# A change to a kernel

A Trainium2 kernel in raw Bass. Each change is traced through the code before it is run; then its result is given, and at the end why.

## The inputs

From the reference program:

~~~python
kernel_name = 'mk_decoder_postln_d4_seqx_r4_2c54ce'
~~~

The reference program's inputs, by name, type and shape:

~~~text
x: float32 [8, 256, 256]
ctx_1024: float32 [8, 120, 256]
fside_SxS2_0: float32 [256, 120]
mask_BxSxS2_ik1: int32 [8, 256, 120]
mask_BxS2_if0: int32 [8, 120]
L0_attn_Wq: float32 [256, 256]
L0_attn_bq: float32 [256]
L0_attn_Wk: float32 [256, 256]
L0_attn_bk: float32 [256]
L0_attn_Wv: float32 [256, 256]
L0_attn_bv: float32 [256]
L0_attn_Wo: float32 [256, 256]
L0_attn_bo: float32 [256]
L0_xattn_Wq: float32 [256, 256]
L0_xattn_bq: float32 [256]
L0_xattn_Wk: float32 [256, 256]
L0_xattn_bk: float32 [256]
L0_xattn_Wv: float32 [256, 256]
L0_xattn_bv: float32 [256]
L0_ffn_Wg: float32 [256, 8]
L0_ffn_W_in: float32 [8, 256, 1024]
L0_ffn_W_out: float32 [8, 512, 256]
L1_attn_w_lqkv: float32 [128, 384]
L1_attn_b_lqkv: float32 [384]
L1_attn_w_gqkv: float32 [128, 384]
L1_attn_b_gqkv: float32 [384]
L1_attn_w_comp: float32 [1024, 256]
L1_attn_b_comp: float32 [256]
L1_attn_w_lproj: float32 [128, 128]
L1_attn_b_lproj: float32 [128]
L1_attn_w_gproj: float32 [128, 128]
L1_attn_b_gproj: float32 [128]
L1_attn_w_gate: float32 [256, 2]
L1_attn_b_gate: float32 [2]
L1_xattn_WQ: float32 [16, 256, 16]
L1_xattn_WK: float32 [16, 256, 16]
L1_xattn_WV: float32 [16, 256, 16]
L1_xattn_WO: float32 [256, 256]
L1_ffn_weight: float32 [256, 256]
L1_ffn_bias: float32 [256]
L2_attn_proj_w: float32 [256, 768]
L2_attn_proj_b: float32 [768]
L2_attn_filter_time: float32 [2, 1, 512, 256]
L2_xattn_Wq: float32 [256, 256]
L2_xattn_bq: float32 [256]
L2_xattn_Wk: float32 [256, 256]
L2_xattn_bk: float32 [256]
L2_xattn_Wv: float32 [256, 256]
L2_xattn_bv: float32 [256]
L2_xattn_random_weights: float32 [256, 256]
L2_xattn_random_bias: float32 [256]
L2_ffn_router_W: float32 [256, 15]
L2_ffn_router_b: float32 [15]
L2_ffn_sW1: float32 [256, 256]
L2_ffn_sb1: float32 [256]
L2_ffn_sW2: float32 [256, 256]
L2_ffn_sb2: float32 [256]
L2_ffn_eW1: float32 [15, 256, 256]
L2_ffn_eb1: float32 [15, 256]
L2_ffn_eW2: float32 [15, 256, 256]
L2_ffn_eb2: float32 [15, 256]
L3_attn_Wq: float32 [256, 256]
L3_attn_bq: float32 [256]
L3_attn_Wk: float32 [256, 256]
L3_attn_bk: float32 [256]
L3_attn_Wv: float32 [256, 2048]
L3_attn_bv: float32 [2048]
L3_attn_gamma: float32 [256]
L3_attn_beta: float32 [256]
L3_xattn_Wq: float32 [256, 256]
L3_xattn_Wk: float32 [256, 256]
L3_xattn_Wv: float32 [256, 256]
L3_xattn_gq: float32 [16]
L3_xattn_bq: float32 [16]
L3_xattn_gk: float32 [16]
L3_xattn_bk: float32 [16]
L3_xattn_Wp: float32 [256, 256]
L3_xattn_bp: float32 [256]
L3_ffn_wqkv: float32 [2, 256, 1536]
L3_ffn_q_scale: float32 [2, 64]
L3_ffn_k_scale: float32 [2, 64]
L3_ffn_wo: float32 [2, 512, 256]
L3_ffn_ln_g: float32 [2, 256]
L3_ffn_ln_b: float32 [2, 256]
L3_ffn_w1: float32 [2, 256, 1364]
L3_ffn_b1: float32 [2, 1364]
L3_ffn_w2: float32 [2, 682, 256]
L3_ffn_b2: float32 [2, 256]
~~~

## The kernel

This version passes the check below. Parts that the changes do not touch are left out, as marked.

~~~python
from contextlib import ExitStack, contextmanager
import numpy as np
import concourse.bass as bass
from concourse import mybir
F32 = mybir.dt.float32
BF16 = mybir.dt.bfloat16
I32 = mybir.dt.int32
U32 = mybir.dt.uint32
ALU = mybir.AluOpType
ACT = mybir.ActivationFunctionType
AX = mybir.AxisListType
P = 128
B, L, D = 8, 256, 256
LC = 120
T = B * L
TILES = T // P
GROUP = 2 * L
GROUPS = T // GROUP
GT = GROUP // P
GC = 2 * LC
KT = D // P
# ... lines 22 to 26 left out
    S = Names()
    S.x_copied = sem("x_copied")
    S.qk_done = sem("qk_done")
    S.q_stored = sem("q_stored")
    S.k_stored = sem("k_stored")
    S.v_done = sem("v_done")
    S.v_stored = sem("v_stored")
    S.scores_done = sem("scores_done")
    S.max_done = sem("max_done")
    S.probs_done = sem("probs_done")
    S.probsT_done = sem("probsT_done")
    S.probsT_stored = sem("probsT_stored")
    S.out_done = sem("out_done")
    S.out_stored = sem("out_stored")
    S.oT_done = sem("oT_done")
    S.oT_stored = sem("oT_stored")
    S.y_done = sem("y_done")
    S.residual_done = sem("residual_done")
    S.var_done = sem("var_done")
    S.rstd_done = sem("rstd_done")
    S.norm_done = sem("norm_done")
    S.xT_done = sem("xT_done")
    S.vector_step = sem("vector_step")
    S.scalar_step = sem("scalar_step")
    S.pool_step = sem("pool_step")
    S.aux_done = sem("aux_done")
    S.aux_stored = sem("aux_stored")
    S.hid_done = sem("hid_done")
    S.hid_stored = sem("hid_stored")
    S.outT_stored = sem("outT_stored")
    S.out_turned = sem("out_turned")
    S.k_normed = sem("k_normed")
    S.x_normed = sem("x_normed")
    S.x_in_used = sem("x_in_used")
    S.x_tok_stored = sem("x_tok_stored")
    S.pair0_stored = sem("pair0_stored")
    S.pair1_stored = sem("pair1_stored")
    S.side_added = sem("side_added")
    S.xT_stored = sem("xT_stored")
    S.back0_stored = sem("back0_stored")
    S.back1_stored = sem("back1_stored")
    S.q_done = sem("q_done")
    S.k_done = sem("k_done")
    S.q_squared = sem("q_squared")
    S.k_squared = sem("k_squared")
    S.q_summed = sem("q_summed")
    S.k_summed = sem("k_summed")
    S.rq_done = sem("rq_done")
    S.rk_done = sem("rk_done")
    S.q_rotated = sem("q_rotated")
    S.k_straight = sem("k_straight")
    S.q_turned = sem("q_turned")
    S.k_turned = sem("k_turned")
    S.stats_done = sem("stats_done")
    S.mean_done = sem("mean_done")
    S.y_added = sem("y_added")
    S.gk_done = sem("gk_done")
    S.gk_stored = sem("gk_stored")
    S.gv_done = sem("gv_done")
    S.gv_stored = sem("gv_stored")
    S.cg_done = sem("cg_done")
    S.cg_stored = sem("cg_stored")
    S.sums_done = sem("sums_done")
    S.table_done = sem("table_done")
    S.slot_done = sem("slot_done")
    S.hot_done = sem("hot_done")
    S.share_done = sem("share_done")
    S.shareT_done = sem("shareT_done")
    S.shareT_stored = sem("shareT_stored")
    S.row_turned = sem("row_turned")
    S.row_stored = sem("row_stored")
    S.inner_done = sem("inner_done")
    S.inner_stored = sem("inner_stored")
    S.back_summed = sem("back_summed")
    S.blank_done = sem("blank_done")
    S.pre_stats = sem("pre_stats")
    S.pre_mean = sem("pre_mean")
    S.pre_var = sem("pre_var")
    S.pre_rstd = sem("pre_rstd")
    S.pre_normed = sem("pre_normed")
    S.mu_done = sem("mu_done")
    S.xc_stored = sem("xc_stored")
    S.sq_stored = sem("sq_stored")
    S.spread_done = sem("spread_done")
    S.root_done = sem("root_done")
    S.inverse_done = sem("inverse_done")
    S.xc_scaled = sem("xc_scaled")
    S.xn_stored = sem("xn_stored")
    S.gelu_done = sem("gelu_done")
    S.bias_added = sem("bias_added")
    S.k_rounded = sem("k_rounded")
    S.gate_stored = sem("gate_stored")
    S.zeros_done = sem("zeros_done")
    S.gate_done = sem("gate_done")
    return S, [S.x_copied, S.gate_done], 93
SPEC = {
    0: [("wq", 2, 256), ("wk", 2, 256), ("wv", 2, 256), ("wo", 2, 256), ("bq", 1, 2), ("bk", 1, 2),
        ("bv", 1, 256), ("bo", 1, 256)],
    1: [("wq", 2, 256), ("wk", 2, 256), ("wv", 2, 256), ("bq", 1, 2), ("bk", 1, 2), ("bv", 1, 256)],
    2: [("w_in", 16, 1024), ("w_out", 32, 256), ("wg", 2, 8)],
    3: [("lq", 1, 128), ("lk", 1, 128), ("lv", 1, 128), ("gq", 1, 128), ("gk", 1, 128), ("gv", 1, 128),
# ... lines 128 to 144 left out
HIGH = 24592
PLACE = {0: 0, 1: HIGH, 2: 0, 3: HIGH, 4: 0, 5: HIGH, 6: 0, 7: HIGH, 8: 0, 9: 17984, 10: 0, 11: 4096}
WEIGHT_WORDS = 28208
WORK_WORDS = 14544
def words(stage):
    return sum(tiles * cols for _, tiles, cols in SPEC[stage])
def weights_of(K, stage):
    at, out = PLACE[stage], {}
    assert at + words(stage) <= WEIGHT_WORDS, (stage, at + words(stage))
    for name, tiles, cols in SPEC[stage]:
        view = K.weights[:, at:at + tiles * cols].rearrange("p (k c) -> p k c", k=tiles)
# ... lines 156 to 160 left out
        self.K, self.at = K, 0
# ... lines 162 to 165 left out
        view = self.K.work[:, self.at:self.at + size]
# ... lines 167 to 177 left out
def turn(nc, K):
    with nc.Block(no_gpsimd_drain=True) as block:
        yield block
    new_turn(nc, K)
def start_weights(sp, K, stage):
    at = PLACE[stage]
    sp.dma_start(K.weights[:, at:at + words(stage)], K.packed[stage]).then_inc(K.weights_loaded, 16)
def weights_are_in(engine, K, stage):
    engine.wait_ge(K.weights_loaded, 16 * (K.stages.index(stage) + 1))
def follow_weights(sp, K, stage):
    weights_are_in(sp, K, stage)
    if K.stages.index(stage) + 1 < len(K.stages):
        start_weights(sp, K, K.stages[K.stages.index(stage) + 1])
def load_weights(nc, K, stage, first=lambda sp: None):
    with turn(nc, K) as block:
        @block.sync
        def _(sp):
            first(sp)
            follow_weights(sp, K, stage)
def mm(nc, out, pairs):
    for i, (lhsT, rhs) in enumerate(pairs):
        ins = nc.tensor.matmul(out, lhsT, rhs, start=(i == 0), stop=(i == len(pairs) - 1))
    return ins
class Chain:
    def __init__(self, engine, semaphore, done=0):
        self.engine, self.semaphore, self.done = engine, semaphore, done
# ... lines 204 to 209 left out
def copy_half(nc, copy, K, xs, g, k):
    copy(xs[:, k, :], K.x_feat[:, k, bass.ds(g * GROUP, GROUP)]).then_inc(K.S.x_copied, 1)
def tail_buffers(K, A, xn=None):
    t = Names()
    t.r = A(GT, D)
    t.xn = A(GT, D) if xn is None else xn
    t.stats = A(GT, 6)
    t.mv = A(GT, 2)
    t.rstd = A(GT)
    return t
def tail_vector(nc, v, K, t, g, y=None, residual=None, whole=None, before=0, round=0, bank=0):
    S = K.S
# ... lines 222 to 231 left out
def add_x(nc, v, K, t, g, y, p, round=0):
    v.wait_ge(K.S.y_done, GT * round + 2 * p + 2)
    nc.vector.tensor_tensor(t.r[:, 2 * p:2 * p + 2, :], y(p), K.x_tok[:, bass.ds(g * GT + 2 * p, 2), :], ALU.add
                            ).then_inc(K.S.residual_done, 2)
def pair_statistics(nc, v, K, t, p, before):
    S = K.S
# ... lines 238 to 245 left out
def normalise_tiles(nc, v, K, t, g, round=0, bank=0):
    S = K.S
# ... lines 248 to 256 left out
    late = Names()
    def vector(v):
        if make_r:
            make_r(v, g)
        for p in range(GT // 2):
            pair_statistics(nc, v, K, t, p, 0)
        normalise_tiles(nc, v, K, t, g, 0, bank)
# ... lines 264 to 266 left out
    late.vector, late.stored = vector, stored
    late.pool = lambda p: tail_pool(nc, p, K, t)
    late.tensor = lambda pe: tail_tensor(nc, pe, K, t, bank=bank)
    late.scalar = lambda a: tail_scalar(nc, a, K, t, g, bank=bank)
    late.sync = lambda sp: load(sp, g)
    late.used = lambda v: v.wait_ge(K.S.norm_done, TAIL_STEPS)
    return late
def run_late(nc, K, t, body, bank, make_r=None, load=lambda sp, g: None):
# ... lines 275 to 282 left out
        def _(sp):
            last.sync(sp)
        @block.gpsimd
        def _(p):
            last.pool(p)
        @block.tensor
        def _(pe):
            last.tensor(pe)
        @block.scalar
        def _(a):
            last.scalar(a)
        @block.vector
        def _(v):
            last.vector(v)
def tail_pool(nc, pool, K, t, round=0):
# ... lines 298 to 302 left out
def tail_tensor(nc, pe, K, t, before=0, bank=0):
# ... lines 304 to 306 left out
def turn_pair(nc, K, x, p, bank=0):
# ... lines 308 to 323 left out
LAG = 3
# ... lines 325 to 452 left out
def tail_buffers2(A):
    t = Names()
    t.stats, t.mv, t.rstd = A(2, 2, 6), A(2, 2, 2), A(2, 2)
    return t
# ... lines 457 to 468 left out
def batch_power(nc, p, K, t, b):
    n = b % 2
    p.wait_ge(K.S.var_done, b + 1)
    nc.gpsimd.tensor_tensor(t.rstd[:, n, :], t.rstd[:, n, :], K.minus_half[:, 0:2], ALU.pow).then_inc(K.S.rstd_done, 1)
def batch_normalise(nc, v, K, t, b):
    v.wait_ge(K.S.rstd_done, b + 1)
    for i in range(2):
        x = K.x_tok[:, 2 * b + i, :]
        ins = nc.vector.tensor_scalar(x, x, t.mv[:, b % 2, i, 0:1], t.rstd[:, b % 2, i:i + 1], ALU.subtract, ALU.mult)
    ins.then_inc(K.S.x_normed, 1)
def batch_turn(nc, pe, K, b, bank):
    pe.wait_ge(K.S.x_normed, b + 1)
    for k in range(KT):
        for i in range(2):
            ins = nc.tensor.transpose(K.bank[bank][:, (2 * k + i) * P:(2 * k + i + 1) * P],
                                      K.x_tok[:, 2 * b + i, k * P:(k + 1) * P], K.ident[:])
    ins.then_inc(K.S.xT_done, 1)
def batch_store(copy, eng, K, b, bank):
    eng.wait_ge(K.S.xT_done, b + 1)
    copy(K.x_feat[:, :, b * L:(b + 1) * L], K.bank[bank][:, :].rearrange("p (k t) -> p k t", k=KT)
         ).then_inc(K.S.xT_stored, 1)
def at_step(t, every, count):
    return t // every if t >= 0 and t % every == 0 and t // every < count else None
def heads_out(nc, K, A, weight, X, Z, least=None):
    S = K.S
    c = Names()
    H, HD, QUADS = 16, 16, 4
# ... lines 496 to 524 left out
    def turn_x(pe, b):
        batch_turn(nc, pe, K, b, Z)
# ... lines 527 to 556 left out
    def residual(v, b):
        x2 = K.x_tok[:, 2 * b:2 * b + 2, :]
        v.wait_ge(S.y_done, b + 1)
        nc.vector.tensor_tensor(x2, x2, K.bank[Z][:, :].rearrange("p (i d) -> p i d", i=2), ALU.add
                                ).then_inc(S.residual_done, 1)
        batch_statistics(nc, v, K, tail, b)
# ... lines 563 to 570 left out
def linear_attention(nc, K):
    W, S, A = weights_of(K, 0), K.S, Arena(K)
    H, HD = 16, 16
# ... lines 574 to 791 left out
    def residual(i):
        v.wait_ge(S.y_done, 2 * i + 2)
        v.wait_ge(S.gate_done, gates + i + 1)
        nc.vector.tensor_tensor(t.r[:, 2 * i:2 * i + 2, :], y(i).rearrange("p (i d) -> p i d", i=2),
                                t.r[:, 2 * i:2 * i + 2, :], ALU.add).then_inc(S.residual_done, 2)
# ... lines 797 to 806 left out
    def project(pe, w, b, keys):
        x, width = (K.ctx_feat[:, :, b * LC:(b + 1) * LC], LC) if keys else (K.x_feat[:, :, b * L:(b + 1) * L], L)
        for m in range(KT):
            ins = mm(nc, K.bank[c.KEYS if keys else c.Q][:, m * width:(m + 1) * width],
                     [(w[:, k, m * P:(m + 1) * P], x[:, k, :]) for k in range(KT)])
        ins.then_inc(S.k_done if keys else S.q_done, 1)
# ... lines 813 to 842 left out
    def turn_x(pe, b):
        if b:
            pe.wait_ge(S.xT_stored, b)
        batch_turn(nc, pe, K, b, c.X)
# ... lines 847 to 902 left out
        def _(sp):
            sp.dma_start(mask, K.mask.rearrange("(i p) k -> p i k", p=P)).then_inc(K.mask_loaded, 16)
            follow_weights(sp, K, 1)
# ... lines 906 to 1000 left out
def mixture_top2(nc, K):
    W, S, A = weights_of(K, 2), K.S, Arena(K)
    E, TOP, HT, ROW, SETS = 8, 2, 4, 258, 3
# ... lines 1004 to 1006 left out
    ALL = TOP * TILES * E
    PARTS = [(e, first, n) for e in range(E) for first, n in ((0, 3), (3, EACH - 3))]
    GROUPED, RING = len(PARTS), 4
# ... lines 1010 to 1298 left out
def local_global_attention(nc, K):
    W, S, A = weights_of(K, 3), K.S, Arena(K)
    H, HD = 8, 16
# ... lines 1302 to 1331 left out
        def _(sp):
            follow_weights(sp, K, 3)
# ... lines 1334 to 1359 left out
    with turn(nc, K) as block:
        @block.sync
        def _(sp):
            fill = K.rows_in.rearrange("(n p) c -> p n c", p=P)
            for k in range(KT):
                sp.dma_start(fill[:, :, k * P:(k + 1) * P], K.ident[:].unsqueeze(1).broadcast_to([P, 62, P])
                             ).then_inc(K.rows_cleared, 16)
            sp.dma_start(fill[:, :, D:D + 2], K.blank[:].unsqueeze(1).broadcast_to([P, 62, 2])
                         ).then_inc(K.rows_cleared, 16)
        @block.gpsimd
        def _(p):
            for b in range(B):
                batch_power(nc, p, K, tail, b)
        @block.tensor
        def _(pe):
# ... lines 1375 to 1440 left out
            def products(u):
# ... lines 1442 to 1450 left out
                for i in range(1 if b is None else 2):
                    for s, h in enumerate(heads(u)):
                        rows = slice(32 * (h % 4), 32 * (h % 4) + 32)
# ... lines 1454 to 1496 left out
            def turn_x(b):
                pe.wait_ge(S.cg_stored, min(b // 2 + 2, GROUPS))
                if b:
                    pe.wait_ge(S.xT_stored, b)
                batch_turn(nc, pe, K, b, YX)
# ... lines 1502 to 1529 left out
        def _(a):
# ... lines 1531 to 1584 left out
            def gates(g):
# ... lines 1586 to 1611 left out
        def _(v):
# ... lines 1613 to 1646 left out
            def normalise(n):
                tiles = 1 if batch_of_unit(2 * n) is None else 2
                e, half = divmod(n, 2)
# ... lines 1650 to 1693 left out
            def residual(b):
                for n in range(2):
                    for c in range(2):
                        x = K.x_tok[:, 2 * b + n, c * P:(c + 1) * P]
                        i = 2 * (b % 2) + n
                        ins = nc.vector.scalar_tensor_tensor(out=x, in0=both[:, b % 2, n, c * P:(c + 1) * P],
                                                             scalar=gate[:, i, c:c + 1], in1=x, op0=ALU.mult, op1=ALU.add)
                ins.then_inc(S.residual_done, 1)
# ... lines 1702 to 1729 left out
def side_attention(nc, K):
    W, S, A = weights_of(K, 4), K.S, Arena(K)
    H, HD = 16, 16
    QUADS, LEAD, RING = 4, 4, 4
    UNITS = B * QUADS
    BACK = LEAD + 5
# ... lines 1736 to 1741 left out
    with turn(nc, K) as block:
        @block.sync
        def _(sp):
            follow_weights(sp, K, 4)
        @block.gpsimd
        def _(p):
            def subtract(u):
                p.wait_ge(S.max_done, u + 1)
                rows = probs[:, u % RING, :, :, :, :].rearrange("p r i s k -> p (r i s) k")
# ... lines 1751 to 1761 left out
        def _(pe):
            def project(b, keys):
# ... lines 1764 to 1777 left out
            def scores(u):
# ... lines 1779 to 1784 left out
                for i in range(2):
                    for r in range(2):
                        rows = slice(32 * (2 * (n % 2) + r), 32 * (2 * (n % 2) + r) + 32)
# ... lines 1788 to 1835 left out
        def _(a):
# ... lines 1837 to 1842 left out
            def exps(u):
                a.wait_ge(S.hid_stored, u + 1)
                rows = probs[:, u % RING, :, :, :, :].rearrange("p r i s k -> p (r i s k)")
# ... lines 1846 to 1922 left out
def quantised_linear(nc, K):
# ... lines 1924 to 1932 left out
        def _(sp):
            follow_weights(sp, K, 5)
# ... lines 1935 to 1950 left out
        def _(p):
            p.wait_ge(S.max_done, 1)
            nc.gpsimd.partition_all_reduce(peaks, peak, P, bass.bass_isa.ReduceOp.max).then_inc(S.aux_done, 1)
    with nc.Fori(0, GROUPS) as g:
        with turn(nc, K) as block:
            @block.gpsimd
            def _(p):
                tail_pool(nc, p, K, t)
            @block.tensor
            def _(pe):
                pe.wait_ge(S.x_copied, 1)
                for i in range(GT):
                    mm(nc, K.bank[2 + i // 2][:, (i % 2) * D:(i % 2 + 1) * D],
                       [(x16[:, k, i * P:(i + 1) * P], w16[:, k, :]) for k in range(KT)]).then_inc(S.y_done, 1)
                tail_tensor(nc, pe, K, t)
            @block.scalar
            def _(a):
                tail_scalar(nc, a, K, t, g)
            @block.vector
            def _(v):
                then = Chain(v, S.vector_step)
                round_to_e4m3(nc, then, x16, K.x_feat[:, :, bass.ds(g * GROUP, GROUP)], scale[:, 0:1], tmp, power
                              ).then_inc(S.x_copied, 1)
                def residual():
                    for i in range(GT // 2):
                        v.wait_ge(S.y_done, 2 * i + 2)
                        then(nc.vector.scalar_tensor_tensor(
                            out=y16[:, 2 * i:2 * i + 2, :], in0=K.bank[2 + i][:, :].rearrange("p (i d) -> p i d", i=2),
                            scalar=out_scale, in1=W["bias"].broadcast_to([P, 2, D]), op0=ALU.mult, op1=ALU.add))
                        nc.vector.tensor_tensor(t.r[:, 2 * i:2 * i + 2, :], y16[:, 2 * i:2 * i + 2, :],
                                                K.x_tok[:, bass.ds(g * GT + 2 * i, 2), :], ALU.add
                                                ).then_inc(S.residual_done, 2)
                tail_vector(nc, v, K, t, g, whole=residual)
def dft_matrices():
    n, k = np.arange(L)[:, None], np.arange(L)[None, :]
    angle = np.pi * ((2 * k + 1) * n % (4 * L)) / (2 * L)
    forward = np.concatenate([np.cos(angle), -np.sin(angle)], axis=1)
# ... lines 1988 to 2095 stand in the diff
    W, S, A = weights_of(K, 7), K.S, Arena(K)
    quarter, biases = A(1), A(2, KT)
    turns, whole = A(2, KT, L + LC), A(2, KT, L + LC)
    turned, folded = A(2, KT, D), A(2, KT, D)
    scored = lambda b: K.bank[c.SCORES][:, 0:2 * LC].rearrange("p (i k) -> p i k", i=2)
    c = one_head(nc, K, A, W, scored)
    STEPS = B + 5
    queries, keys = slice(0, L), slice(L, L + LC)
    with turn(nc, K) as block:
        @block.sync
        def _(sp):
            follow_weights(sp, K, 7)
        @block.gpsimd
        def _(p):
            nc.gpsimd.memset(quarter, float(np.pi / 2)).then_inc(S.pool_step, 1)
            for t in range(STEPS):
                if (b := at_step(t - 2, 1, B)) is not None:
                    batch_power(nc, p, K, c.tail, b)
        @block.tensor
        def _(pe):
            weights_are_in(pe, K, 7)
            for n, w in enumerate((W["wq"], W["wk"])):
# ... lines 2118 to 2127 left out
            for n in range(2):
                pe.wait_ge(S.aux_stored, n + 1)
# ... lines 2130 to 2133 left out
            pe.wait_ge(S.hid_stored, 3)
            for t in range(STEPS):
                if (b := at_step(t, 1, B)) is not None:
                    if b:
                        pe.wait_ge(S.q_turned, 2 * b)
                    c.project(pe, folded[:, 1, :, :], b, True)
# ... lines 2140 to 2235 left out
def mixture_top3(nc, K):
    W, S, A = weights_of(K, 8), K.S, Arena(K)
    E, TOP, ROW = 15, 3, 258
    ALL = TOP * TILES * E
    TILED = (TOP * T - E) // P + E
    RING, ROWS, SETS, REGS = 4, 8, 6, 8
# ... lines 2242 to 2252 left out
    tail = tail_buffers2(A)
# ... lines 2254 to 2256 left out
    experts, edges, tiles = A(E), A(TILES), A(TILED)
# ... lines 2258 to 2262 left out
    used, first, ends, ones = A(E), A(E), A(E), A(E)
    place, slot = A(TOP, TILES), A(TOP, TILES, dt=U32)
    reach, owner, table = A(E, TILES), A(TILED), A(TILED, dt=I32)
# ... lines 2266 to 2270 left out
    half = 2 * TILES * E
    CHUNKS = 4
    assert words(9) % CHUNKS == 0
    with turn(nc, K) as block:
# ... lines 2275 to 2318 left out
        def _(p):
# ... lines 2320 to 2351 left out
            for j in range(TILED):
                r = j % RING
                p.wait_ge(S.out_stored, j + 1)
                to = xt[:, j % ROWS, D + 1:D + 2].bitcast(U32)
# ... lines 2356 to 2494 left out
        def _(v):
# ... lines 2496 to 2529 left out
            sides = ((slice(0, 2), half, 0), (slice(2, 3), ALL - half, 1))
# ... lines 2531 to 2566 left out
            for b in range(B):
                x2 = K.x_tok[:, 2 * b:2 * b + 2, :]
# ... lines 2569 to 2588 left out
            def add_back(b):
                x2 = K.x_tok[:, 2 * b:2 * b + 2, :]
# ... lines 2591 to 2600 left out
def grouped_attention(nc, K):
    W, S, A = weights_of(K, 9), K.S, Arena(K)
    H, HD = 8, 32
    PAIRS, LEAD = 4, 6
    UNITS, QUADS = B * PAIRS, B * PAIRS // 2
    BACK = LEAD + 12
    STEPS = PAIRS * (B - 1) + BACK + 3
    TB, X, Y = (4, 5), 6, 7
    qT, kT, xs = A(2, KT, L), A(2, KT, L), A(2, KT, L)
# ... lines 2610 to 2615 left out
    tail = tail_buffers2(A)
# ... lines 2617 to 2640 left out
        def _(p):
            for t in range(STEPS):
                if (b := at_step(t - BACK, PAIRS, B)) is not None:
                    batch_power(nc, p, K, tail, b)
                if (b := at_step(t, PAIRS, B)) is not None:
                    p.wait_ge(S.pre_var, b + 1)
                    nc.gpsimd.tensor_tensor(pre.rstd[:, b % 2, :], pre.rstd[:, b % 2, :], K.minus_half[:, 0:2], ALU.pow
                                            ).then_inc(S.pre_rstd, 1)
# ... lines 2649 to 2661 left out
            def project(kind, w, b):
                take(kind, b)
                for m in range(KT):
                    ins = mm(nc, K.bank[Y][:, m * L:(m + 1) * L],
                             [(w[:, k, m * P:(m + 1) * P], xs[:, b % 2, k, :]) for k in range(KT)])
                ins.then_inc(S.aux_done, 1)
# ... lines 2668 to 2878 left out
            def residual(b):
                x = K.x_tok[:, 2 * b:2 * b + 2, :]
                v.wait_ge(K.y_in[b % 2], 16 * (b // 2 + 1))
                nc.vector.tensor_tensor(x, x, y[:, b % 2, :, :], ALU.add).then_inc(S.residual_done, 1)
# ... lines 2883 to 2912 left out
def sigmoid_attention(nc, K):
    W, S, A = weights_of(K, 10), K.S, Arena(K)
    H, HD, PAD = 16, 16, 32
# ... lines 2916 to 2938 left out
        def _(sp):
            follow_weights(sp, K, 10)
# ... lines 2941 to 3155 left out
            def residual(b):
                x2 = K.x_tok[:, 2 * b:2 * b + 2, :]
                v.wait_ge(S.y_done, b + 1)
                v.wait_ge(S.y_added, b + 1)
                nc.vector.tensor_tensor(x2, x2, K.bank[Z][:, :].rearrange("p (i d) -> p i d", i=2), ALU.add
                                        ).then_inc(S.residual_done, 1)
# ... lines 3162 to 3207 left out
def local_attention(nc, K, W, layer):
    S, A = K.S, Arena(K)
    H, HD, PAIRS = 8, 64, 4
# ... lines 3211 to 3235 left out
        def _(p):
            nc.gpsimd.memset(seen, 0.0).then_inc(S.pool_step, 1)
            p.wait_ge(S.pool_step, 1)
            for at, sign in ((0, 1), (P, -1), (2 * P, 1)):
                nc.gpsimd.affine_select(out=seen[:, at:at + P], in_=seen[:, at:at + P], compare_op=ALU.is_ge,
                                        fill=MASKED, base=0, pattern=[[-sign, P]], channel_multiplier=sign)
# ... lines 3242 to 3258 left out
    with turn(nc, K) as block:
# ... lines 3260 to 3279 left out
        def _(pe):
# ... lines 3281 to 3329 left out
            def products(u):
# ... lines 3331 to 3337 left out
                for s in range(2):
                    half, cols = slice(HD * s, HD * s + HD), slice((2 * m + s) * HD, (2 * m + s + 1) * HD)
                    nc.tensor.matmul(K.bank[X][half, 0:L], vh[:, b % 3, 0, cols], probsT[:, u % 2, s, 0:L],
                                     start=True, stop=False)
                for s in range(2):
                    half, cols = slice(HD * s, HD * s + HD), slice((2 * m + s) * HD, (2 * m + s + 1) * HD)
# ... lines 3344 to 3375 left out
            def turn_x(b):
# ... lines 3377 to 3488 left out
        def _(v):
# ... lines 3490 to 3567 left out
            def residual(b):
                v.wait_ge(S.y_done, b + 1)
                if b == 0:
                    v.wait_ge(K.x_saved_stored, 16)
                x2 = K.x_tok[:, 2 * b:2 * b + 2, :]
                nc.vector.tensor_tensor(x2, K.bank[M][:, :].rearrange("p (i d) -> p i d", i=2), x2, ALU.add
                                        ).then_inc(S.residual_done, 1)
# ... lines 3575 to 3605 left out
def local_ffn(nc, K, W, layer, last):
    S, A = K.S, Arena(K)
    HT, LEAD, RING = 6, 6, 4
    CHUNKS, PART = B * HT, 64
# ... lines 3610 to 3617 left out
    tail = tail_buffers2(A)
    w1, w2 = W["w1"][:, 2 * layer:2 * layer + 2, :], W["w2"][:, HT * layer:HT * layer + HT, :]
    def x2(b):
# ... lines 3621 to 3623 left out
    with turn(nc, K) as block:
# ... lines 3625 to 3652 left out
        def _(pe):
            def mean(b):
# ... lines 3655 to 3658 left out
                for k in range(KT):
                    x, cols = columns(b, k)
# ... lines 3661 to 3755 left out
        def _(v):
            def centre(b):
# ... lines 3758 to 3761 left out
                for k in range(KT):
                    x, cols = columns(b, k)
# ... lines 3764 to 3783 left out
            def products(n):
# ... lines 3785 to 3788 left out
                rows = slice(0, P if f < HT - 1 else PART)
# ... lines 3790 to 3792 left out
            def residual(b):
                v.wait_ge(S.y_done, b + 1)
                if last:
                    v.wait_ge(S.x_in_used, b + 1)
                else:
                    v.wait_ge(S.bias_added, b + 1)
                nc.vector.tensor_tensor(x2(b), x2(b), K.bank[Y][:, :].rearrange("p (i d) -> p i d", i=2), ALU.add
                                        ).then_inc(S.residual_done, 1)
# ... lines 3801 to 3815 left out
def local_transformer(nc, K):
    W = weights_of(K, 11)
    def save_x(sp):
        sp.dma_start(K.x_saved.rearrange("(i p) d -> p i d", p=P), K.x_tok[:]).then_inc(K.x_saved_stored, 16)
    load_weights(nc, K, 11, first=save_x)
# ... lines 3821 to 3824 left out
def decoder(nc, K, x_tok, x_feat, ctx_feat, mask, out):
    with ExitStack() as ctx:
        def sbuf(name, shape, dt=F32):
            return ctx.enter_context(nc.sbuf_tensor(name, shape, dt))
        K.x_tok = sbuf("x_tok", [P, TILES, D])
        K.x_feat = sbuf("x_feat", [P, KT, T])
        K.ctx_feat = sbuf("ctx_feat", [P, KT, B * LC])
        K.weights = sbuf("weights", [P, WEIGHT_WORDS])
# ... lines 3833 to 3837 left out
        K.bank = [ctx.enter_context(nc.psum_tensor(f"bank{i}", [P, 512], F32)) for i in range(8)]
        K.S, (first, last), count = allocate_signals(lambda name: ctx.enter_context(nc.semaphore(name)))
        K.signal_range = range(first.num, last.num + 1)
        assert len(K.signal_range) == count
        K.weights_loaded = ctx.enter_context(nc.semaphore("weights_loaded"))
        x_feat_loaded = ctx.enter_context(nc.semaphore("x_feat_loaded"))
        K.inputs_loaded = ctx.enter_context(nc.semaphore("inputs_loaded"))
        K.mask_loaded = ctx.enter_context(nc.semaphore("mask_loaded"))
        K.x_saved_stored = ctx.enter_context(nc.semaphore("x_saved_stored"))
        K.result_stored = ctx.enter_context(nc.semaphore("result_stored"))
        K.out = out
        K.mask = mask
        K.rows = nc.dram_tensor("head_rows", (B, 8, L, 32), F32, kind="Internal").ap()
        K.x_saved = nc.dram_tensor("x_saved", (T, D), F32, kind="Internal").ap()
        K.slots_in = nc.dram_tensor("slots_in", (6400, D), F32, kind="Internal").ap()
        K.slots_out = nc.dram_tensor("slots_out", (5120, D), F32, kind="Internal").ap()
        K.back_loaded_top2 = [ctx.enter_context(nc.semaphore(f"back_loaded_top2_{r}")) for r in range(4)]
        K.sent_top2 = [ctx.enter_context(nc.semaphore(f"sent_top2_{r}")) for r in range(4)]
        K.slots_loaded = [ctx.enter_context(nc.semaphore(f"slots_loaded_{r}")) for r in range(3)]
        K.scattered_top2 = ctx.enter_context(nc.semaphore("scattered_top2"))
        K.back_cleared = ctx.enter_context(nc.semaphore("back_cleared"))
        K.x_in_loaded = [ctx.enter_context(nc.semaphore(f"x_in_loaded_{r}")) for r in range(2)]
        K.y_in = [ctx.enter_context(nc.semaphore(f"y_in_{r}")) for r in range(2)]
        K.heads_out = [ctx.enter_context(nc.semaphore(f"heads_out_{r}")) for r in range(2)]
# ... lines 3862 to 3867 stand in the diff
        K.row_loaded = [ctx.enter_context(nc.semaphore(f"row_loaded_{r}")) for r in range(8)]
        K.expert_loaded = [ctx.enter_context(nc.semaphore(f"expert_loaded_{r}")) for r in range(6)]
        K.sent = [ctx.enter_context(nc.semaphore(f"sent_{r}")) for r in range(4)]
        K.back_loaded = [ctx.enter_context(nc.semaphore(f"back_loaded_{r}")) for r in range(4)]
        S = K.S
        K.blank = sbuf("blank", [P, 2])
        with turn(nc, K) as block:
            @block.sync
            def _(sp):
                sp.dma_start(K.x_feat[:], x_feat.rearrange("(k p) t -> p k t", p=P)).then_inc(x_feat_loaded, 16)
                start_weights(sp, K, K.stages[0])
                sp.dma_start(K.x_tok[:], x_tok.rearrange("(i p) d -> p i d", p=P)).then_inc(K.inputs_loaded, 16)
                sp.dma_start(K.ctx_feat[:], ctx_feat.rearrange("(k p) t -> p k t", p=P)).then_inc(K.inputs_loaded, 16)
                sp.wait_ge(x_feat_loaded, 16)
# ... lines 3882 to 3902 left out
        with turn(nc, K) as block:
            @block.sync
            def _(sp):
                sp.wait_ge(K.result_stored, 16 * B)
def rows(a, tiles):
    return a.reshape(tiles, P, -1).transpose(1, 0, 2).reshape(P, -1)
def pad_heads(w, heads, hd):
    out = np.zeros(w.shape[:-1] + (heads, 32), w.dtype)
    out[..., :hd] = w.reshape(w.shape[:-1] + (heads, hd))
    return out.reshape(w.shape[:-1] + (heads * 32,))
# ... lines 3913 to 3956 left out
def pack_6(I):
    i = named(I, "L2_attn_")
    dft, idft = dft_matrices()
# ... lines 3960 to 3982 left out
def pack_11(I):
# ... lines 3984 to 3988 left out
    def cols(a):
# ... lines 3990 to 3994 left out
PACK = {0: pack_0, 1: pack_1, 2: pack_2, 3: pack_3, 4: pack_4, 5: pack_5, 6: pack_6, 7: pack_7, 8: pack_8, 9: pack_9,
        10: pack_10, 11: pack_11}
def kernel(**inputs):
    import concourse.bacc as bacc
    from concourse.bass_utils import run_bass_kernel_spmd as run
    I = {k: np.asarray(v) for k, v in inputs.items()}
# ... lines 4001 to 4008 left out
    for s in K.stages:
        given = PACK[s](I)
# ... lines 4011 to 4026 left out
~~~

## The check

Each version is built for the chip and then run in the instruction-level simulator with its race detector on. The run must end, and the outputs must be finite and agree with the reference within bounds. A version can fail by a data race, a semaphore race, a deadlock, NaN or inf, wrong values, a read of memory that it has not written, or a refusal by the build. The simulator fills memory that was never written with NaN and refuses most reads of bytes that still belong to an earlier tile.

## Change 1, to the kernel above

~~~diff
--- before.py
+++ after.py
@@ -1988,108 +1988,243 @@
     inverse = np.concatenate([np.cos(angle).T, -np.sin(angle).T], axis=0) / L
     return forward.astype(np.float32), inverse.astype(np.float32)
 def long_convolution(nc, K):
-    load_weights(nc, K, 6)
     W, S, A = weights_of(K, 6), K.S, Arena(K)
-    ORDER = 2
-    xs = A(KT, GROUP)
-    gates = A(ORDER + 1, 2, 2, D)
-    filt = A(ORDER, 4, D)
-    spec = A(4, 2, D)
-    part = A(4, 2, D)
-    t = tail_buffers(K, A)
+    ORDER, STEPS = 2, B + 4
+    GATES, HALVES, BACK, X = (0, 1, 2), (3, 4), (5, 6), 7
+    gates = A(2, ORDER + 1, 2 * D)
+    sides = A(2, 2, 2, D)
+    direct, crossed = A(2, 2, 2, D), A(2, 2, 2, D)
+    spec = A(ORDER, 2, 2, D)
+    folded = A(2, 2, D)
+    odd_side = A(2, D)
+    tail = tail_buffers2(A)
+    at = words(6)
+    def spare(*shape):
+        nonlocal at
+        n = int(np.prod(shape))
+        view = K.weights[:, at:at + n]
+        at += n
+        assert at <= HIGH
+        names = "abcd"[:len(shape)]
+        return view.rearrange(f"p ({' '.join(names)}) -> p {' '.join(names)}", **dict(zip(names[:-1], shape)))
+    table, taps = spare(2, 2, P), spare(ORDER, 2, D)
+    filt, filt_x = spare(ORDER, 2, 2, D), spare(ORDER, 2, 2, D)
+    flipped = spare(2, D)
+    first = {}
+    for name, tiles, cols in SPEC[6]:
+        first[name] = sum(n * c for _, n, c in SPEC[6][:len(first)])
     with turn(nc, K) as block:
+        @block.sync
+        def _(sp):
+            weights_are_in(sp, K, 6)
+            half = P // 2
+            for odd in range(2):
+                for k in range(KT):
+                    rows, to = K.packed[6][odd:P:2, :], slice(half * k, half * k + half)
+                    dft = rows[:, first["dft"] + 2 * D * k:first["dft"] + 2 * D * (k + 1)].rearrange(
+                        "p (a c) -> p a c", a=2)[:, :, 0:P]
+                    sp.dma_start(table[to, odd, :, :], dft).then_inc(K.tables_loaded, 16)
+                    given = rows[:, first["taps"]:first["taps"] + 4 * D].rearrange("p (s k d) -> p s k d", s=ORDER, k=KT)
+                    sp.dma_start(taps[to, :, odd, :], given[:, :, k, :]).then_inc(K.tables_loaded, 16)
+            follow_weights(sp, K, 6)
+        @block.gpsimd
+        def _(p):
+            def combine(q):
+                b, s = divmod(q, 2)
+                p.wait_ge(S.probs_done, q + 1)
+                if b:
+                    p.wait_ge(*((S.pool_step, b), (S.out_done, 2 * b))[s])
+                nc.gpsimd.tensor_tensor(spec[:, s, :, :, :], direct[:, q % 2, :, :, :], crossed[:, q % 2, :, :, :], ALU.add
+                                        ).then_inc(S.side_added, 1)
+            def fold(b):
+                p.wait_ge(S.side_added, 2 * b + 1)
+                if b:
+                    p.wait_ge(S.out_done, 2 * b - 1)
+                for which, op in ((0, ALU.add), (1, ALU.subtract)):
+                    ins = nc.gpsimd.tensor_tensor(folded[:, which, :, :], spec[:, 0, 0, :, :], spec[:, 0, 1, :, :], op)
+                ins.then_inc(S.pool_step, 1)
+            for t in range(STEPS):
+                if (b := at_step(t - 1, 1, B)) is not None:
+                    combine(2 * b + 1)
+                if (b := at_step(t, 1, B)) is not None:
+                    combine(2 * b)
+                if (b := at_step(t, 1, B)) is not None:
+                    fold(b)
+                if (b := at_step(t - 1, 1, B)) is not None:
+                    batch_power(nc, p, K, tail, b)
         @block.tensor
         def _(pe):
+            def project(b, e):
+                if b:
+                    pe.wait_ge(S.q_stored, 3 * (b - 1) + e + 1)
+                for i in range(2):
+                    tokens = slice(b * L + i, (b + 1) * L, 2) if e < ORDER else slice(b * L + i * P, b * L + (i + 1) * P)
+                    ins = mm(nc, K.bank[GATES[e]][:, i * D:(i + 1) * D],
+                             [(K.x_feat[:, k, tokens], W["proj"][:, k, e * D:(e + 1) * D]) for k in range(KT)])
+                ins.then_inc(S.qk_done, 1)
+            def filters(s):
+                for odd in range(2):
+                    for n in range(2):
+                        ins = mm(nc, K.bank[3 + 2 * s + odd][:, n * D:(n + 1) * D],
+                                 [(table[:, odd, n, :], taps[:, s, odd, :])])
+                ins.then_inc(S.aux_done, 1)
+            def forward(b, s):
+                q = 2 * b + s
+                if s:
+                    pe.wait_ge(S.gate_done, b + 1)
+                else:
+                    pe.wait_ge(S.q_stored, 3 * b + 1)
+                if q:
+                    pe.wait_ge(S.hid_stored, q)
+                else:
+                    pe.wait_ge(S.table_done, 1)
+                for odd in range(2):
+                    for n in range(2):
+                        ins = mm(nc, K.bank[HALVES[odd]][:, n * D:(n + 1) * D],
+                                 [(table[:, odd, n, :], gates[:, b % 2, 0, odd * D:(odd + 1) * D])])
+                ins.then_inc(S.scores_done, 1)
+            def backward_even_odd(b):
+                pe.wait_ge(S.pool_step, b + 1)
+                if b:
+                    pe.wait_ge(S.gate_done, b)
+                else:
+                    pe.wait_ge(S.table_done, 2)
+                for odd in range(2):
+                    ins = mm(nc, K.bank[BACK[0]][:, odd * D:(odd + 1) * D],
+                             [(W["idft"][:, 2 * n, odd:D:2], folded[:, odd, n, :]) for n in range(2)])
+                ins.then_inc(S.out_done, 1)
+            def backward(b):
+                pe.wait_ge(S.side_added, 2 * b + 2)
+                if b:
+                    pe.wait_ge(S.y_added, b)
+                else:
+                    pe.wait_ge(S.aux_stored, 1)
+                for m in range(2):
+                    to = slice(m * P, (m + 1) * P)
+                    ins = mm(nc, K.bank[BACK[1]][:, m * D:(m + 1) * D],
+                             [(W["idft"][:, 2 * n, to], spec[:, 1, 0, n, :]) for n in range(2)] +
+                             [(flipped[:, n, to], spec[:, 1, 1, n, :]) for n in range(2)])
+                ins.then_inc(S.out_done, 1)
+            def turn_x(b):
+                if b:
+                    pe.wait_ge(S.xT_stored, b)
+                batch_turn(nc, pe, K, b, X)
+            weights_are_in(pe, K, 6)
+            for e in range(ORDER + 1):
+                project(0, e)
+            pe.wait_ge(K.tables_loaded, 128)
             for s in range(ORDER):
-                for m in range(4):
-                    ins = mm(nc, K.bank[2 * s + m // 2][:, (m % 2) * D:(m % 2 + 1) * D],
-                             [(W["dft"][:, k, m * P:(m + 1) * P], W["taps"][:, 2 * s + k, :]) for k in range(2)])
-                ins.then_inc(S.aux_done, 1)
+                filters(s)
+            for t in range(STEPS):
+                if (b := at_step(t, 1, B)) is not None:
+                    forward(b, 0)
+                if (b := at_step(t + 1, 1, B)) is not None and b:
+                    project(b, 0)
+                    project(b, 1)
+                if (b := at_step(t + 1, 1, B)) is not None and b:
+                    project(b, 2)
+                if (b := at_step(t - 1, 1, B)) is not None:
+                    backward(b)
+                if (b := at_step(t, 1, B)) is not None:
+                    backward_even_odd(b)
+                if (b := at_step(t - 2, 1, B)) is not None:
+                    turn_x(b)
+                if (b := at_step(t, 1, B)) is not None:
+                    forward(b, 1)
+        @block.scalar
+        def _(a):
+            def store_odd(n, bank):
+                if n:
+                    a.wait_ge(*((S.table_done, n) if n <= 2 else (S.hid_stored, n - 2)))
+                nc.scalar.copy(odd_side.rearrange("p n d -> p (n d)"), K.bank[bank][:, :]).then_inc(S.back0_stored, 1)
+            weights_are_in(a, K, 6)
+            for n in range(2):
+                nc.scalar.copy(flipped[:, n, 0:D:2], W["idft"][:, 2 * n, 0:D:2])
+                ins = nc.scalar.mul(flipped[:, n, 1:D:2], W["idft"][:, 2 * n, 1:D:2], -1.0)
+            ins.then_inc(S.aux_stored, 1)
+            for s in range(ORDER):
+                a.wait_ge(S.aux_done, s + 1)
+                store_odd(s, 4 + 2 * s)
+            for s in range(ORDER):
+                a.wait_ge(S.table_done, s + 1)
+                nc.scalar.mul(filt_x[:, s, :, 0, :], filt[:, s, :, 1, :], -1.0)
+                nc.scalar.copy(filt_x[:, s, :, 1, :], filt[:, s, :, 0, :]).then_inc(S.aux_stored, 1)
+            for t in range(STEPS):
+                if (b := at_step(t, 1, B)) is not None:
+                    a.wait_ge(S.scores_done, 2 * b + 1)
+                    store_odd(2 * b + 2, HALVES[1])
+                if (b := at_step(t - 2, 1, B)) is not None:
+                    batch_store(nc.scalar.copy, a, K, b, X)
+                if (b := at_step(t, 1, B)) is not None:
+                    a.wait_ge(S.scores_done, 2 * b + 2)
+                    store_odd(2 * b + 3, HALVES[1])
         @block.vector
         def _(v):
+            def add_sides(to, bank, n):
+                v.wait_ge(S.back0_stored, n + 1)
+                even = K.bank[bank][:, :].rearrange("p (n d) -> p n d", n=2)
+                nc.vector.tensor_tensor(to[:, 0, :, :], even, odd_side, ALU.add)
+                return nc.vector.tensor_tensor(to[:, 1, :, :], even, odd_side, ALU.subtract)
+            def store_gates(b, e):
+                v.wait_ge(S.qk_done, 3 * b + e + 1)
+                if b >= 2:
+                    v.wait_ge((S.scores_done, S.gate_done, S.residual_done)[e], (2 * b - 2, b - 1, b - 1)[e])
+                nc.vector.tensor_tensor(gates[:, b % 2, e, :].rearrange("p (i d) -> p i d", i=2),
+                                        K.bank[GATES[e]][:, :].rearrange("p (i d) -> p i d", i=2),
+                                        W["bproj"][:, :, e * D:(e + 1) * D].broadcast_to([P, 2, D]), ALU.add
+                                        ).then_inc(S.q_stored, 1)
+            def filtered(b, s):
+                q = 2 * b + s
+                v.wait_ge(S.scores_done, q + 1)
+                if q >= 2:
+                    v.wait_ge(S.probs_done, q - 1)
+                x = sides[:, q % 2, :, :, :]
+                add_sides(x, HALVES[0], q + 2).then_inc(S.hid_stored, 1)
+                v.wait_ge(S.hid_stored, q + 1)
+                if q < 2:
+                    v.wait_ge(S.aux_stored, q + 2)
+                if q >= 2:
+                    v.wait_ge(S.side_added, q - 1)
+                for n, to, by in ((0, direct, filt), (1, crossed, filt_x)):
+                    ins = nc.vector.tensor_tensor(to[:, q % 2, :, :, :], x[:, :, n:n + 1, :].broadcast_to([P, 2, 2, D]),
+                                                  by[:, s, :, :, :], ALU.mult)
+                ins.then_inc(S.probs_done, 1)
+            def gate(b):
+                v.wait_ge(S.out_done, 2 * b + 1)
+                v.wait_ge(S.q_stored, 3 * b + 2)
+                nc.vector.tensor_tensor(gates[:, b % 2, 0, :], K.bank[BACK[0]][:, :], gates[:, b % 2, 1, :], ALU.mult
+                                        ).then_inc(S.gate_done, 1)
+            def residual(b):
+                x2, y = K.x_tok[:, 2 * b:2 * b + 2, :], gates[:, b % 2, 2, :]
+                v.wait_ge(S.out_done, 2 * b + 2)
+                v.wait_ge(S.q_stored, 3 * b + 3)
+                nc.vector.tensor_tensor(y, K.bank[BACK[1]][:, :], y, ALU.mult).then_inc(S.y_added, 1)
+                v.wait_ge(S.y_added, b + 1)
+                nc.vector.tensor_tensor(x2, x2, y.rearrange("p (i d) -> p i d", i=2), ALU.add
+                                        ).then_inc(S.residual_done, 1)
+                batch_statistics(nc, v, K, tail, b)
+            weights_are_in(v, K, 6)
+            for e in range(ORDER + 1):
+                store_gates(0, e)
             for s in range(ORDER):
                 v.wait_ge(S.aux_done, s + 1)
-                for n in range(2):
-                    nc.vector.tensor_copy(filt[:, s, 2 * n:2 * n + 2, :],
-                                          K.bank[2 * s + n][:, :].rearrange("p (m d) -> p m d", m=2))
-    def body(g, late):
-        with turn(nc, K) as block:
-            @block.tensor
-            def _(pe):
-                pe.wait_ge(S.x_copied, KT)
-                for e in range(ORDER + 1):
-                    for j in range(2):
-                        for i in range(2):
-                            ins = mm(nc, K.bank[2 * e + j][:, i * D:(i + 1) * D],
-                                     [(xs[:, k, (2 * j + i) * P:(2 * j + i + 1) * P],
-                                       W["proj"][:, k, e * D:(e + 1) * D]) for k in range(KT)])
-                        ins.then_inc(S.qk_done, 1)
-                late.tensor(pe)
-                for s in range(ORDER):
-                    pe.wait_ge(S.q_stored, 2 * (ORDER + 1))
-                    if s:
-                        pe.wait_ge(S.gate_done, 2)
-                    for m in (0, 2, 1, 3):
-                        mm(nc, K.bank[m][:, :], [(W["dft"][:, k, m * P:(m + 1) * P],
-                                                  gates[:, 0, k, :, :].rearrange("p j d -> p (j d)"))
-                                                 for k in range(2)]).then_inc(S.scores_done, 1)
-                    for f in range(2):
-                        pe.wait_ge(S.pool_step, 4 * s + 2 * f + 2)
-                        for m in range(2):
-                            for n in (f, f + 2):
-                                ins = nc.tensor.matmul(K.bank[4 + m][:, :], W["idft"][:, n, m * P:(m + 1) * P],
-                                                       spec[:, n, :, :].rearrange("p j d -> p (j d)"),
-                                                       start=(n == 0), stop=(n == 3))
-                            if f:
-                                ins.then_inc(S.out_done, 1)
-            @block.gpsimd
-            def _(p):
-                late.pool(p)
-                for n in range(4):
-                    s, f = divmod(n, 2)
-                    if n >= 2:
-                        p.wait_ge(S.out_done, 2 * s)
-                    for which, op in ((0, ALU.subtract), (2, ALU.add)):
-                        p.wait_ge(S.probs_done, 4 * n + which + 2)
-                        nc.gpsimd.tensor_tensor(spec[:, f + which, :, :], part[:, which, :, :],
-                                                part[:, which + 1, :, :], op).then_inc(S.pool_step, 1)
-            @block.scalar
-            def _(a):
-                copy_half(nc, nc.scalar.copy, K, xs, g, 1)
-                late.scalar(a)
-            @block.vector
-            def _(v):
-                copy_half(nc, nc.vector.tensor_copy, K, xs, g, 0)
-                late.vector(v)
-                for e in range(ORDER + 1):
-                    for j in range(2):
-                        v.wait_ge(S.qk_done, 2 * e + j + 1)
-                        nc.vector.tensor_tensor(gates[:, e, :, j, :],
-                                                K.bank[2 * e + j][:, :].rearrange("p (i d) -> p i d", i=2),
-                                                W["bproj"][:, :, e * D:(e + 1) * D].broadcast_to([P, 2, D]), ALU.add
-                                                ).then_inc(S.q_stored, 1)
-                for s in range(ORDER):
-                    for f in range(2):
-                        n = 2 * s + f
-                        v.wait_ge(S.scores_done, 4 * s + 2 * f + 2)
-                        for which, (x, y) in enumerate(((f, f), (2 + f, 2 + f), (f, 2 + f), (2 + f, f))):
-                            if n:
-                                v.wait_ge(S.pool_step, 2 * n - 1 + which // 2)
-                            ins = nc.vector.tensor_tensor(
-                                part[:, which, :, :], K.bank[x][:, :].rearrange("p (j d) -> p j d", j=2),
-                                filt[:, s, y:y + 1, :].broadcast_to([P, 2, D]), ALU.mult)
-                            ins.then_inc(S.probs_done, 1)
-                    for m in range(2):
-                        v.wait_ge(S.out_done, 2 * s + m + 1)
-                        ins = nc.vector.tensor_tensor(gates[:, 0, m, :, :].rearrange("p j d -> p (j d)"),
-                                                      K.bank[4 + m][:, :],
-                                                      gates[:, s + 1, m, :, :].rearrange("p j d -> p (j d)"), ALU.mult)
-                        ins.then_inc(S.gate_done if s == 0 else S.y_done, 1 if s == 0 else 2)
-                v.wait_ge(S.y_done, 4)
-                late.used(v)
-                for p in range(GT // 2):
-                    add_x(nc, v, K, t, g, lambda j: gates[:, 0, :, j, :], p)
-    run_late(nc, K, t, body, bank=6)
+                add_sides(filt[:, s, :, :, :], 3 + 2 * s, s).then_inc(S.table_done, 1)
+            for t in range(STEPS):
+                if (b := at_step(t - 1, 1, B)) is not None:
+                    filtered(b, 1)
+                if (b := at_step(t, 1, B)) is not None:
+                    filtered(b, 0)
+                if (b := at_step(t + 1, 1, B)) is not None and b:
+                    store_gates(b, 0)
+                    store_gates(b, 1)
+                if (b := at_step(t, 1, B)) is not None:
+                    gate(b)
+                if (b := at_step(t - 1, 1, B)) is not None:
+                    residual(b)
+                if (b := at_step(t + 1, 1, B)) is not None and b:
+                    store_gates(b, 2)
+                if (b := at_step(t - 2, 1, B)) is not None:
+                    batch_normalise(nc, v, K, tail, b)
 TWO_PI = 2 * np.pi
 ROUND = 1.5 * 2 ** 23
 def random_feature_attention(nc, K):
@@ -3862,6 +3997,7 @@
         K.rows_in = nc.dram_tensor("rows_in", (62 * P, 258), F32, kind="Internal").ap()
         K.rows_back = nc.dram_tensor("rows_back", (3 * T, D), F32, kind="Internal").ap()
         K.weights_part = ctx.enter_context(nc.semaphore("weights_part"))
+        K.tables_loaded = ctx.enter_context(nc.semaphore("tables_loaded"))
         K.rows_cleared = ctx.enter_context(nc.semaphore("rows_cleared"))
         K.bias_copied = ctx.enter_context(nc.semaphore("bias_copied"))
         K.scattered_in = ctx.enter_context(nc.semaphore("scattered_in"))
~~~

### Trace

1. Hunks in order.
- `long_convolution` loses `load_weights`, the `Fori` body and `run_late`. It becomes one unrolled turn over B=8 batches with STEPS=12.
- Work buffers: `gates`, `sides`, `direct`/`crossed`, `spec`, `folded`, `odd_side`, `tail`. Spare weight words hold `table`, `taps`, `filt`, `filt_x`, `flipped`.
- Sync gains eight table DMAs on `K.tables_loaded`, then `follow_weights`.
- Pool gets combine, fold and power. PE gets project (banks 0-2), filters (3-6), forward (3,4), backward (5,6) and turn (7). Scalar gets `flipped`, `odd_side`, `filt_x` and stores. Vector gets the rest.
- The decoder hunk allocates `tables_loaded`.

2. Space. Work words: 3072 + 4×2048 (`sides`, `direct`, `crossed`, `spec`) + 1024 + 512 + 36 = 12836, against 14544. Spare words are 512+1024+2048+2048+512 = 6144, starting at `words(6)`. The old code's indexing gives dft 1024, taps 1024, proj 1536, idft 1024 and bproj 768, so about 11520 in all, below HIGH = 24592. The stage 7 load that `follow_weights` starts lands at HIGH and cannot touch the spare words.

3. Table DMAs. For odd, k: source rows `odd:P:2` give 64 rows, destination `64k..64k+63`; row j of `table[:, odd]` is token 2j+odd. Shapes are [64,2,128] and [64,2,256] on both sides. Eight DMAs × 16 = 128, and PE waits `K.tables_loaded, 128` before `filters`. That is the full total, which the Trainium skill's DMA page requires before the data counts as landed. `first[name]` uses `len(first)` before insertion, so the prefix sums are right.

4. Arithmetic of the halved spectrum. For frequency L-1-k the angle is πn minus that of k, so cosine gains (-1)^n and -sin gains -(-1)^n. With E, O the transforms of even and odd tokens, side 0 is E+O and side 1 is E-O, whose conjugate is the high bin. `direct + crossed` gives xre·fre - xim·fim and xre·fim + xim·fre, since `filt_x` is (-fim, fre). Going back, the high bin contributes (-1)^n(cos·re - sin·im), which is `flipped` on `spec[:,1,1]`. `folded` 0 (sum) feeds even tokens and 1 (difference) odd ones. Does the token order agree? `project` strides tokens by 2 for e=0,1 and leaves e=2 contiguous; `gate` multiplies in split order, and `backward` and `residual` use contiguous order. They agree.

5. Operands. `tensor_tensor` in `filtered` has free dims 2, 2 (step 0 on the broadcast input), 256: three, matching the skill's 3-D layout. Every Vector op reads at most one PSUM tensor, because the odd half was copied to `odd_side` by Scalar. Pool touches only SBUF. Matmul outputs are 256 columns in one bank, each accumulation group finished before the next `start` in that bank; the strided `idft[:, 2n, odd:D:2]` has 128 columns.

6. Setup. Scalar: `flipped` → aux_stored 1. `store_odd(0,4)` after aux_done 1; Vector `add_sides(filt0, 3, 0)` waits back0_stored 1, gives table_done 1. `store_odd(1,6)` waits table_done 1, so `odd_side` has been read. Then filt1 → table_done 2, and `filt_x` gives aux_stored 2, 3. `filtered` for q=0,1 waits q+2 = 2, 3. Vector's own earlier write of `filt` is ordered through table_done and aux_stored. Is bank 6 free when `backward(0)` writes? PE passed `table_done, 2` in `backward_even_odd(0)` at t=0, and that follows back0_stored 2.

7. Counters. out_done: even_odd(0)=1, backward(0)=2, even_odd(1)=3, so 2b+1 and 2b+2 as waited. scores_done: forward(b,s)=2b+s+1. side_added on Pool goes q=0; 1,2; 3,4, so q+1. q_stored and qk_done rise 3b+e+1. back0_stored n+1 is issued n = 0,1,2,3... All match.

8. Buffer reuse. `odd_side`: `store_odd(n)` for n≥3 waits hid_stored n-2, which add_sides n-1 produces; n=2 waits table_done 2. Banks 3/4: forward q waits hid_stored q, after both Vector's read of bank 3 and Scalar's read of bank 4. `direct` slot q%2: side_added q-1 means combine q-2 is done. `sides` waits probs_done q-1. `spec[0]` waits pool_step b (the fold); `spec[1]` waits out_done 2b (backward b-1). `folded` waits out_done 2b-1.

`gates` slot for b=2: e=0 scores_done 2 (forward(0,1)), e=1 gate_done 1, e=2 residual_done 1. Bank 5 waits gate_done b; bank 6 waits y_added b; bank 7 waits xT_stored b.

9. Is there a cycle? Trip t=3 on PE: forward(3,0) needs hid_stored 6, from filtered(2,1) at Vector's trip 3, which needs scores_done 6 and back0_stored 8, both from trip 2. project(4,*) needs q_stored up to 12, from Vector trip 2. backward(2) needs side_added 6 (Pool trip 3, after filtered(2,1)). even_odd(3) needs pool_step 4, from filtered(3,0). turn_x(1) needs x_normed 2, from `batch_normalise` at the end of Vector trip 3. Before it Vector needs gate(3), residual(2) and store_gates(4,2), whose PE producers all precede turn_x(1); rstd_done 2 came from Pool trip 2. Then forward(3,1) has gate_done 4.

Scalar trip 3 places batch_store(1) before its last store_odd, the same order as PE. At t=0 the `and b` guard yields project(1); at t=7 no project(8); trips 8 and 9 drain residual(7) and turn(7). No cycle.

10. x_feat: batch_store(b) follows xT_done, and project(b) preceded that on PE, so the overwrite is ordered. x_tok: residual and normalise touch only batch b, and turn follows x_normed. `batch_statistics` is among the left-out lines; its call order, residual(t-1) a trip after normalise(t-3), leaves two slots enough.

11. Removed waits: `x_copied` and `late.*` went with `xs` and `t`. `load_weights` is replaced by `weights_are_in` on Sync, PE, Scalar and Vector; Pool reads no weights. `follow_weights` still runs once, keeping the load count.

12. Weighing. No fault was found. The riskiest access is the single `odd_side` shared by Scalar and Vector, closed by `a.wait_ge(*((S.table_done, n) if n <= 2 else (S.hid_stored, n - 2)))`. The forecast is a pass, with residual risk in the unseen helpers and packing.

Verdict before the run: it passes the check (chance of passing: 84 in 100).

### Result

The version passed the check.

## Why change 1 passed

A near version deadlocked:

~~~text
DeadlockException: Deadlock detected!
simulate(): machine quiescent with 7 timeline(s) still parked — deadlock:
  Core 0: DVE waits for an instruction of its own.
  The program has branches, so an instruction said to be still to come may never run.
  Core 0: DVE is stuck at I-10734 (TensorTensor, kernel.py:2172): residual_done (Sem116) is 0 and must be >= 1. DVE I-10742 (TensorTensor, kernel.py:2203) would add 1, but comes 5 instructions after this wait, on the same engine; 71 more instructions would add to it.
[cut]
~~~

From that version to this one:

~~~diff
--- before.py
+++ after.py
@@ -2218,10 +2218,10 @@
                     store_gates(b, 0)
                     store_gates(b, 1)
-                if (b := at_step(t + 1, 1, B)) is not None and b:
-                    store_gates(b, 2)
                 if (b := at_step(t, 1, B)) is not None:
                     gate(b)
                 if (b := at_step(t - 1, 1, B)) is not None:
                     residual(b)
+                if (b := at_step(t + 1, 1, B)) is not None and b:
+                    store_gates(b, 2)
                 if (b := at_step(t - 2, 1, B)) is not None:
                     batch_normalise(nc, v, K, tail, b)
~~~

The easiest place to break is the reuse of the two `gates` slots for e=2. `store_gates(b, 2)` overwrites `gates[:, b % 2, 2, :]`, which `residual(b - 2)` reads and rewrites. For b>=2 it therefore waits on `S.residual_done` for `b - 1`.

At Vector trip t the call is `store_gates(t + 1, 2)`, so the wait asks for t. The last of those increments comes from `residual(t - 1)`, in the same trip on the same engine. At t=1, `store_gates(2, 2)` needs `residual_done` 1, which only `residual(0)` can supply.

Here `residual(b)` stands before that call, so the increment is already in the queue ahead of the wait. `residual(0)` itself needs `out_done` 2 from `backward(0)`, which PE issues in its trip 1. On PE, `project(2, 2)` before it needs only `q_stored` 6, stored in Vector trip 0.

The near version put `store_gates(b, 2)` before `gate(b)` and `residual(b)`. Its message matches: DVE stuck, `residual_done` 0, must be >= 1, the next increment five instructions later on the same engine. The skill's statement that VectorE is strict FIFO decides this: a later instruction cannot release an earlier wait. The reuse wait and call order come from the code.

On a chip. No chip run of this version is shown, and a pass in the simulator leaves that open.

The trace in hindsight. The forecast was right. Step 9 carried most of the verdict, running trip 3 across the engines. It only partly reached the risk the near version shows: step 8 lists "e=2 residual_done 1", and step 9 places `residual(2)` before `store_gates(4,2)`, but it checks only their PE producers. It does not say that `store_gates(4,2)` waits for `residual_done` 3, which `residual(2)` supplies just before it. Step 12 named `odd_side` instead as riskiest. Step 10 leaned on the left-out `batch_statistics`, and step 12 left helpers and packing open; the pass settles those for the simulator only.

To carry over. When an unrolled pipeline adds a slot-reuse wait on an in-order engine for an increment that only the same engine makes, check that the increment satisfying it is issued earlier on that same queue, at the first trip where the wait is active.
